# A change to a kernel

A Trainium2 kernel in raw Bass. Each change is traced through the code before it is run; then its result is given, and at the end why.

## The inputs

From the reference program:

~~~python
kernel_name = 'mk_adj_resnorm_d1_adj_r2_a086b0'
_drawn_inputs = setup_inputs
def setup_inputs(seed: int=0):
    np.random.seed(seed)
    _w = jnp.asarray
    def _rec_inputs():
        import jax
        import jax.numpy as jnp
        _gk = jax.random.key(seed)
        x = -0.0005963 + 1.001 * jax.random.normal(jax.random.fold_in(_gk, 1), (2048, 256), jnp.float32)
        _a = jax.random.bernoulli(jax.random.fold_in(_gk, 2), 0.00195312, (2048, 2048))
        _a = jnp.logical_or(_a, jnp.swapaxes(_a, -1, -2))
        _a = jnp.logical_or(_a, jnp.eye(2048, dtype=bool))
        _af = _a.astype(jnp.float32)
        adj = _af
        return (x, adj)
    x, adj = _rec_inputs()
    def _L0_gnn_setup():
        import jax, jax.numpy as jnp
        import numpy as np
        N = 3072
        D_IN = 256
        D_OUT = 256
        DENSITY = 0.005
        key = jax.random.key(seed)
        ks = jax.random.split(key, 12)
        x = jax.random.normal(ks[0], (N, D_IN), dtype=jnp.float32)
        adj_a = (jax.random.uniform(ks[1], (N, N)) < DENSITY).astype(jnp.float32)
        adj_b = (jax.random.uniform(ks[2], (N, N)) < DENSITY).astype(jnp.float32)
        W_sa = jax.random.normal(ks[3], (D_IN, D_OUT), dtype=jnp.float32) * (1.414 / np.sqrt(D_IN + D_OUT))
        a_sa = jax.random.normal(ks[4], (1, 2 * D_OUT), dtype=jnp.float32) * (1.414 / np.sqrt(1 + 2 * D_OUT))
        stdv = 1.0 / np.sqrt(D_OUT)
        W_gcnb = jax.random.uniform(ks[5], (D_IN, D_OUT), minval=-stdv, maxval=stdv, dtype=jnp.float32)
        b_gcnb = jax.random.uniform(ks[6], (D_OUT,), minval=-stdv, maxval=stdv, dtype=jnp.float32)
        s = 1.0 / np.sqrt(2 * D_IN)
        Wa = jax.random.uniform(ks[7], (1, 2 * D_IN), minval=-s, maxval=s, dtype=jnp.float32)
        ba = jax.random.uniform(ks[8], (1,), minval=-s, maxval=s, dtype=jnp.float32)
        Wb = jax.random.uniform(ks[9], (1, 2 * D_IN), minval=-s, maxval=s, dtype=jnp.float32)
        bb = jax.random.uniform(ks[10], (1,), minval=-s, maxval=s, dtype=jnp.float32)
        return {'x': x, 'adj_a': adj_a, 'adj_b': adj_b, 'W_sa': W_sa, 'a_sa': a_sa, 'W_gcnb': W_gcnb, 'b_gcnb': b_gcnb, 'Wa': Wa, 'ba': ba, 'Wb': Wb, 'bb': bb}
    _L0_gnn_all = _L0_gnn_setup()
    _L0_gnn_in = {k: v for k, v in _L0_gnn_all.items() if k in ('W_sa', 'a_sa', 'W_gcnb', 'b_gcnb', 'Wa', 'ba', 'Wb', 'bb')}
    del _L0_gnn_all
    return {'x': x, 'adj': adj, 'L0_gnn_W_sa': _L0_gnn_in['W_sa'], 'L0_gnn_a_sa': _L0_gnn_in['a_sa'], 'L0_gnn_W_gcnb': _L0_gnn_in['W_gcnb'], 'L0_gnn_b_gcnb': _L0_gnn_in['b_gcnb'], 'L0_gnn_Wa': _L0_gnn_in['Wa'], 'L0_gnn_ba': _L0_gnn_in['ba'], 'L0_gnn_Wb': _L0_gnn_in['Wb'], 'L0_gnn_bb': _L0_gnn_in['bb']}
def setup_inputs(seed=0):
    import zlib
    import numpy as np
    out = dict(_drawn_inputs(seed))
    spreads = {}
    factors = {'L0_gnn_a_sa': 2.97, 'L0_gnn_b_gcnb': 8.0, 'L0_gnn_Wa': 2.918}
    for name, (base, spread) in spreads.items():
        noise = np.random.default_rng([zlib.crc32(name.encode()), seed]).standard_normal(out[name].shape)
        drawn = base * np.exp(spread * noise) if base else spread * noise
        out[name] = jnp.asarray(drawn.astype(out[name].dtype))
    for name, factor in factors.items():
        out[name] = (out[name] * factor).astype(out[name].dtype)
    return out
~~~

## The kernel

This version passes the check below. Parts that the changes do not touch are left out, as marked.

~~~python
from contextlib import ExitStack
import concourse.bass as bass
from concourse import mybir
P = 128
ALU = mybir.AluOpType
ACT = mybir.ActivationFunctionType
F32 = mybir.dt.float32
F32R = mybir.dt.float32r
SLOPE = 0.01
EPS_ATTN = 1e-5
EPS_NORM = 1e-5
def gnn_layer(nc, x, adj, W_sa, a_sa, W_gcnb, b_gcnb, Wa, ba, Wb, bb, out):
    N, D = x.shape
    TILES = N // P
    KC = D // P
    QB = 4
    QPT = TILES // QB
    QUADS = TILES * QPT
    GT = 2
    QPG = GT * QPT
    GROUPS = TILES // GT
    BODY_TILES = 2 * GT
    BODY = BODY_TILES * QPT
    TURNS = TILES // BODY_TILES
    LOOK = 4
    PRO = 4
    PRO_TURNS = TILES // PRO
    XR = 2
    C_LR = D
    C_G = D + 2
    C_NBR = C_G + D
    C_OWN = C_NBR + 2
    WC = C_OWN + 2
    HN = D + 2
    GN = D + 2
    with ExitStack() as ctx:
        def sb(name, shape, dt=F32):
            return ctx.enter_context(nc.sbuf_tensor(name, shape, dt))
        def psum(name):
            return ctx.enter_context(nc.psum_tensor(name, [P, 512], F32))
        def sem(name):
            return ctx.enter_context(nc.semaphore(name))
        ident = sb("ident", [P, P])
        ident_r = sb("ident_r", [P, P], F32R)
        w_raw = sb("w_raw", [P, KC, WC])
        w_hi = sb("w_hi", [P, KC, WC], F32R)
        w_lo = sb("w_lo", [P, KC, WC], F32R)
# ... lines 48 to 50 left out
        bias_row = sb("bias_row", [P, D])
# ... lines 52 to 65 left out
        expo = sb("expo", [P, 2, TILES, GT * P])
        adjT = sb("adjT", [P, 4, QB * P], F32R)
        e_full = sb("e_full", [P, 2, QB * P])
        e_hi = sb("e_hi", [P, 4, QB * P], F32R)
        e_lo = sb("e_lo", [P, 4, QB * P], F32R)
        x_res = sb("x_res", [P, 2, D])
        row = sb("row", [P, 2, D])
        gates = sb("gates", [P, 2, 4])
        stats = sb("stats", [P, 2, 6])
        moments = sb("moments", [P, 2, 2])
        rstd = sb("rstd", [P, 2, 1])
        norm_consts = sb("norm_consts", [P, 2])
        tr = [psum(f"tr{i}") for i in range(4)]
        acc_e = [psum(f"acc_e{i}") for i in range(2)]
        acc_g = [psum(f"acc_g{i}") for i in range(2)]
        w_sa_in = sem("w_sa_in")
        a_in = sem("a_in")
        w_gcnb_in = sem("w_gcnb_in")
        gate_rows_in = sem("gate_rows_in")
        biases_in = sem("biases_in")
        x_loaded = [sem(f"x_loaded{i}") for i in range(XR)]
        adj_loaded = [sem(f"adj_loaded{i}") for i in range(2)]
        xres_loaded = [sem(f"xres_loaded{i}") for i in range(2)]
        stored = [sem(f"stored{i}") for i in range(2)]
        ident_zero = sem("ident_zero")
        ident_ready = sem("ident_ready")
        ident_r_ready = sem("ident_r_ready")
        zeros_ready = sem("zeros_ready")
        gate_cols_tr = sem("gate_cols_tr")
        score_w = sem("score_w")
        w_sa_hi = sem("w_sa_hi")
        w_sa_lo = sem("w_sa_lo")
        w_gcnb_hi = sem("w_gcnb_hi")
        w_gcnb_lo = sem("w_gcnb_lo")
# ... lines 100 to 109 left out
        h_lo_ready = sem("h_lo_ready")
# ... lines 111 to 115 left out
        sl_row_ready = sem("sl_row_ready")
# ... lines 117 to 133 left out
        g_scaled = sem("g_scaled")
        acc_used = sem("acc_used")
        bias_added = sem("bias_added")
        z_ready = sem("z_ready")
        z_tanh = sem("z_tanh")
# ... lines 139 to 147 left out
        x_pairs = x.rearrange("(n s p) d -> n p s d", s=2, p=P)
        x_rows = x.rearrange("(t p) d -> t p d", p=P)
        adj_rows = adj.rearrange("(t p) j -> t p j", p=P)
        out_rows = out.rearrange("(t p) d -> t p d", p=P)
        LOADED = 16
        BIASES = 3 * LOADED
        sl_banks = [tr[1], acc_e[1], acc_g[1], acc_e[1]]
        block = ctx.enter_context(nc.Block())
        def exists(it, n):
            return not isinstance(it, int) or BODY * it + n < QUADS
        def has_node_tile(it, s):
            return not isinstance(it, int) or PRO * it + s < TILES
        def run_node_tiles(eng, node_tile):
            for s in range(2):
                node_tile(0, s)
            with eng.Fori(0, PRO_TURNS - 1) as it:
                for s in range(2, 2 + PRO):
                    node_tile(it, s)
        def run_steps(eng, step, head_step):
            for n in range(QPG):
                head_step(n)
            with eng.Fori(0, TURNS - 1) as it:
                for n in range(QPG, QPG + BODY):
                    step(it, n)
            for n in range(QPG, BODY):
                step(TURNS - 1, n)
        @block.sync
        def _(sp):
            nc.sync.dma_start(x_in[:, 0], x_pairs[0]).then_inc(x_loaded[0], 16)
            nc.sync.dma_start(w_raw[:, :, 0:D], W_sa.rearrange("(k p) d -> p k d", p=P)).then_inc(w_sa_in, 16)
            nc.sync.dma_start(a_bcast[:], a_sa[0].partition_broadcast(P)).then_inc(a_in, 16)
            nc.sync.dma_start(w_raw[:, :, C_G:C_G + D],
                              W_gcnb.rearrange("(k p) d -> p k d", p=P)).then_inc(w_gcnb_in, 16)
            nc.sync.dma_start(gate_rows[0:2 * KC, :],
                              Wa.rearrange("o (c p) -> (o c) p", p=P)).then_inc(gate_rows_in, 16)
            nc.sync.dma_start(gate_rows[2 * KC:4 * KC, :],
                              Wb.rearrange("o (c p) -> (o c) p", p=P)).then_inc(gate_rows_in, 16)
            for s in range(1, XR):
                nc.sync.dma_start(x_in[:, s], x_pairs[s]).then_inc(x_loaded[s], 16)
            with sp.Fori(1, TILES // 2 // XR) as it:
                for s in range(XR):
                    sp.wait_ge(xT_tr, 2 * XR * it + 2 * s + 2 - 2 * XR)
                    nc.sync.dma_start(x_in[:, s], x_pairs[XR * it + s]).then_inc(x_loaded[s], 16)
            nc.sync.dma_start(bias_row[:], b_gcnb.partition_broadcast(P)).then_inc(biases_in, 16)
            nc.sync.dma_start(gate_bias[:, 0:1], ba.partition_broadcast(P)).then_inc(biases_in, 16)
            nc.sync.dma_start(gate_bias[:, 1:2], bb.partition_broadcast(P)).then_inc(biases_in, 16)
            for s in range(2):
                nc.sync.dma_start(x_res[:, s], x_rows[s]).then_inc(xres_loaded[s], 16)
            def store_row(t, s):
                sp.wait_ge(out_ready, t + 1)
                nc.sync.dma_start(out_rows[t], row[:, s]).then_inc(stored[s], 16)
            with sp.Fori(0, TILES // 2 - 1) as it:
                for s in range(2):
                    store_row(2 * it + s, s)
                    nc.sync.dma_start(x_res[:, s], x_rows[2 * it + s + 2]).then_inc(xres_loaded[s], 16)
            for s in range(2):
                store_row(TILES - 2 + s, s)
            for s in range(2):
                sp.wait_ge(stored[s], LOADED * TILES // 2)
        @block.gpsimd
        def _(pool):
            nc.gpsimd.memset(ident[:], 0.0).then_inc(ident_zero, 1)
            pool.wait_ge(ident_zero, 1)
            nc.gpsimd.affine_select(out=ident[:], in_=ident[:], compare_op=ALU.not_equal, fill=1.0, base=0,
                                    pattern=[[-1, P]], channel_multiplier=1).then_inc(ident_ready, 1)
            nc.gpsimd.memset(h_hi[:, :, D + 1:D + 2].bitcast(F32), 0.0).then_inc(zeros_ready, 1)
            nc.gpsimd.memset(h_lo[:, :, D + 1:D + 2].bitcast(F32), 0.0).then_inc(zeros_ready, 1)
            nc.gpsimd.memset(norm_consts[:, 0:1], EPS_NORM).then_inc(norm_consts_ready, 1)
            nc.gpsimd.memset(norm_consts[:, 1:2], -0.5).then_inc(norm_consts_ready, 1)
            pool.wait_ge(norm_consts_ready, 2)
            def load_adj(t, s):
                nc.gpsimd.dma_start(adj_in[:, s], adj_rows[t]).then_inc(adj_loaded[s], 16)
            def reload_adj(t, s):
                pool.wait_ge(adj_tr, QPT * t + QPT)
                load_adj(t + 2, s)
            def deviation(t, slot):
                pool.wait_ge(mom_ready, t + 1)
                nc.gpsimd.tensor_tensor(rstd[:, slot], moments[:, slot, 1:2], norm_consts[:, 0:1],
                                        ALU.add).then_inc(var_ready, 1)
                pool.wait_ge(var_ready, t + 1)
                nc.gpsimd.tensor_tensor(rstd[:, slot], rstd[:, slot], norm_consts[:, 1:2],
                                        ALU.pow).then_inc(rstd_ready, 1)
            def normalise(t, slot):
                deviation(t, slot)
                pool.wait_ge(rstd_ready, t + 1)
                pool.sem_inc(rstd_seen, 1)
                nc.gpsimd.tensor_scalar(row[:, slot], row[:, slot], moments[:, slot, 0:1], rstd[:, slot],
                                        ALU.subtract, ALU.mult).then_inc(out_ready, 1)
            pool.wait_ge(x_loaded[0], 2 * LOADED)
            load_adj(0, 0)
            pool.wait_ge(x_loaded[1], 2 * LOADED)
            load_adj(1, 1)
            for s in range(2):
                reload_adj(s, s)
            with pool.Fori(0, TILES // 2 - 2) as it:
                for s in range(2):
                    reload_adj(2 * it + s + 2, s)
                    normalise(2 * it + s, s)
            for t in range(TILES - 4, TILES - 1):
                normalise(t, t % 2)
            deviation(TILES - 1, (TILES - 1) % 2)
        @block.tensor
        def _(pe):
            def transpose_x(it, s):
                if s % 2 == 0:
                    pe.wait_ge(x_loaded[s // 2 % 2], LOADED * (it + s // PRO) + LOADED)
                if not (isinstance(it, int) and PRO * it + s < PRO):
                    pe.wait_ge(xT_lo_ready, PRO * it + s - PRO + 1)
                for k in range(KC):
                    last = nc.tensor.transpose(tr[s % PRO][:, k * P:(k + 1) * P],
                                               x_in[:, s // 2 % 2, s % 2, k * P:(k + 1) * P], ident[:])
                last.then_inc(xT_tr, 1)
            def project(it, s):
                pe.wait_ge(xT_hi_ready, PRO * it + s + 1)
                pe.wait_ge(xT_lo_ready, PRO * it + s + 1)
                first_use = isinstance(it, int) and PRO * it + s < 2
                for ps, lo_col, cols, bank_used, done in (
                        (acc_e[s % 2], 0, C_G, h_lo_ready, proj_e_done),
                        (acc_g[s % 2], C_G, WC - C_G, y_lo_ready, proj_g_done)):
                    if not first_use:
                        pe.wait_ge(bank_used, PRO * it + s - 1)
                    if first_use and s == 0 and ps is acc_e[0]:
                        for part in (w_sa_hi, w_sa_lo, score_w_lo):
                            pe.wait_ge(part, 1)
                    if first_use and s == 0 and ps is acc_g[0]:
                        for part in (w_gcnb_hi, w_gcnb_lo, gate_w_lo):
                            pe.wait_ge(part, 1)
                    terms = [(xt, w, k) for k in range(KC) for xt, w in ((xT_hi, w_hi), (xT_hi, w_lo), (xT_lo, w_hi))]
                    for n, (xt, w, k) in enumerate(terms):
# ... lines 277 to 285 left out
            def node_tile(it, s):
                if has_node_tile(it, s + 2):
                    transpose_x(it, s + 2)
                project(it, s)
            run_node_tiles(pe, node_tile)
            def spread_sl(c):
                for b in range(QB):
                    last = nc.tensor.transpose(sl_banks[c][:, b * P:(b + 1) * P],
                                               score_99[:, c * QB + b, 0:1].broadcast_to([P, P]), ident[:])
                last.then_inc(sl_tr, 1)
            def transpose_adj(it, n):
                tile, q = n // QPT, n % QPT
                if q == 0:
                    pe.wait_ge(adj_loaded[tile % 2], (LOADED * (BODY_TILES // 2)) * it + LOADED * (tile // 2 + 1))
                if not (isinstance(it, int) and BODY * it + n < 4):
                    pe.wait_ge(adjT_ready, BODY * it + n - 3)
                for b in range(QB):
                    j = (q * QB + b) * P
                    last = nc.tensor.transpose(tr[n % 4][:, b * P:(b + 1) * P].bitcast(F32R),
                                               adj_in[:, tile % 2, j:j + P], ident_r[:])
                last.then_inc(adj_tr, 1)
            def multiply_adj(it, n):
                tile, q = n // QPT, n % QPT
                ps_g = acc_g[tile % 2]
                if q == 0 and not (isinstance(it, int) and BODY_TILES * it + tile < 2):
                    pe.wait_ge(g_scaled, BODY_TILES * it + tile - 1)
                pe.wait_ge(adjT_ready, BODY * it + n + 1)
                for b in range(QB):
                    j = q * QB + b
                    blk = adjT[:, n % 4, b * P:(b + 1) * P]
                    nc.tensor.matmul(ps_g[:, 0:GN], blk, y_hi[:, j], start=(j == 0), stop=False)
                    last = nc.tensor.matmul(ps_g[:, 0:GN], blk, y_lo[:, j], start=False, stop=(j == TILES - 1))
                last.then_inc(adj_mm_done, 1)
            def multiply_e(it, n):
                tile, q = n // QPT, n % QPT
                ps_e = acc_e[tile % 2]
                if q == 0 and not (isinstance(it, int) and BODY_TILES * it + tile < 2):
                    pe.wait_ge(z_ready, BODY_TILES * it + tile - 1)
                pe.wait_ge(e_hi_ready, BODY * it + n + 1)
                for b in range(QB):
                    j = q * QB + b
                    blk = e_hi[:, n % 4, b * P:(b + 1) * P]
                    nc.tensor.matmul(ps_e[:, 0:HN], blk, h_hi[:, j], start=(j == 0), stop=False)
                    nc.tensor.matmul(ps_e[:, 0:HN], blk, h_lo[:, j], start=False, stop=False)
                pe.wait_ge(e_lo_ready, BODY * it + n + 1)
                for b in range(QB):
                    j = q * QB + b
                    last = nc.tensor.matmul(ps_e[:, 0:HN], e_lo[:, n % 4, b * P:(b + 1) * P], h_hi[:, j],
                                            start=False, stop=(j == TILES - 1))
                last.then_inc(mm_done, 1)
            pe.wait_ge(h_lo_ready, QB)
            spread_sl(0)
            pe.wait_ge(ident_r_ready, 1)
            transpose_adj(0, 0)
            project(PRO_TURNS - 1, PRO - 2)
            pe.wait_ge(sl_row_ready, 1)
            transpose_adj(0, 1)
            project(PRO_TURNS - 1, PRO - 1)
            for n in range(2, LOOK):
                transpose_adj(0, n)
            pe.wait_ge(y_lo_ready, TILES - 1)
            for n in range(QPT - 1):
                multiply_adj(0, n)
            pe.wait_ge(y_lo_ready, TILES)
            multiply_adj(0, QPT - 1)
            pe.wait_ge(h_lo_ready, TILES)
            spread_sl(1)
            spread_sl(2)
            pe.wait_ge(zeros_ready, 2)
            pe.wait_ge(scale_col_lo, 1)
            def head_step(n):
                transpose_adj(0, n + LOOK)
                if n == 1:
                    pe.wait_ge(sl_row_ready, 2)
                    spread_sl(3)
                if n == QPT - 1:
                    pe.wait_ge(sl_row_ready, TILES // QB)
                if n >= QPT - 1:
                    multiply_adj(0, n + 1)
                multiply_e(0, n)
            def step(it, n):
                if exists(it, n + LOOK):
                    transpose_adj(it, n + LOOK)
                if exists(it, n + 1):
                    multiply_adj(it, n + 1)
                multiply_e(it, n)
            run_steps(pe, step, head_step)
        @block.scalar
        def _(act):
            act.wait_ge(ident_ready, 1)
            nc.scalar.copy(ident_r[:], ident[:]).then_inc(ident_r_ready, 1)
            def split_x(it, s):
                act.wait_ge(xT_tr, PRO * it + s + 1)
                if not (isinstance(it, int) and PRO * it + s < PRO):
                    act.wait_ge(proj_g_done, PRO * it + s - PRO + 1)
                nc.scalar.copy(xT_hi[:, s % PRO], tr[s % PRO][:, 0:D]).then_inc(xT_hi_ready, 1)
            def take_h(it, s):
                t = PRO * it + s
                act.wait_ge(proj_e_done, PRO * it + s + 1)
                nc.scalar.activation(node_scale[:, bass.ds(t, 1), :], acc_e[s % 2][:, C_LR + 1:C_LR + 2].unsqueeze(1),
                                     ACT.Exp, scale=-SLOPE).then_inc(node_scale_ready, 1)
                act.wait_ge(node_scale_ready, PRO * it + s + 1)
                nc.scalar.mul(h_hi[:, bass.ds(t, 1), 0:D], acc_e[s % 2][:, 0:D].unsqueeze(1),
                              node_scale[:, bass.ds(t, 1), 0]).then_inc(h_hi_ready, 1)
            def take_y(it, s):
                act.wait_ge(proj_g_done, PRO * it + s + 1)
                nc.scalar.copy(y_hi[:, bass.ds(PRO * it + s, 1), :],
                               acc_g[s % 2][:, 0:GN].unsqueeze(1)).then_inc(y_hi_ready, 1)
            def node_tile(it, s):
                take_h(it, s)
                split_x(it, s + 2)
                take_y(it, s)
# ... lines 398 to 400 left out
            split_x(0, 1)
            act.wait_ge(w_gcnb_in, LOADED)
            nc.scalar.copy(w_hi[:, :, C_G:C_G + D], w_raw[:, :, C_G:C_G + D]).then_inc(w_gcnb_hi, 1)
            run_node_tiles(act, node_tile)
            def take_sl(c):
                act.wait_ge(sl_tr, c + 1)
                nc.scalar.copy(sl_row[:, c * QB * P:(c + 1) * QB * P], sl_banks[c][:]).then_inc(sl_row_ready, 1)
            def exponentiate(it, grp, q):
                act.wait_ge(expo_arg, 4 * QPT * it + 2 * (QPT * grp + q) + 2)
                buf = expo[:, grp % 2, QB * q:QB * (q + 1), :]
                nc.scalar.activation(buf, buf, ACT.Exp, scale=-1.0).then_inc(expo_ready, 1)
            def copy_adjT(it, n):
                act.wait_ge(adj_tr, BODY * it + n + 1)
                if not (isinstance(it, int) and BODY * it + n < 4):
                    act.wait_ge(adj_mm_done, BODY * it + n - 3)
                nc.scalar.copy(adjT[:, n % 4], tr[n % 4][:]).then_inc(adjT_ready, 1)
            def round_e(it, n):
                act.wait_ge(e_ready, BODY * it + n + 1)
                if not (isinstance(it, int) and BODY * it + n < 4):
                    act.wait_ge(mm_done, BODY * it + n - 3)
                nc.scalar.copy(e_hi[:, n % 4], e_full[:, n % 2]).then_inc(e_hi_ready, 1)
            def tanh_gates(it, tile):
                slot = tile % 2
                act.wait_ge(logit_ready, BODY_TILES * it + tile + 1)
                nc.scalar.activation(gates[:, slot, 0:2], gates[:, slot, 0:2], ACT.Tanh,
                                     scale=0.5).then_inc(gate_tanh, 1)
            def scale_g(it, tile):
                slot = tile % 2
                act.wait_ge(gate_ready, BODY_TILES * it + tile + 1)
                if not (isinstance(it, int) and BODY_TILES * it + tile < 2):
                    act.wait_ge(stored[slot], (LOADED * BODY_TILES // 2) * it + LOADED * (tile // 2))
                nc.scalar.mul(row[:, slot], acc_g[slot][:, 0:D], gates[:, slot, 1:2]).then_inc(g_scaled, 1)
            def tanh_z(it, tile):
                slot = tile % 2
                act.wait_ge(z_ready, BODY_TILES * it + tile + 1)
                nc.scalar.activation(row[:, slot], row[:, slot], ACT.Tanh, scale=0.5).then_inc(z_tanh, 1)
            take_sl(0)
            copy_adjT(0, 0)
            take_h(PRO_TURNS - 1, PRO - 2)
            take_y(PRO_TURNS - 1, PRO - 2)
            exponentiate(0, 0, 0)
            copy_adjT(0, 1)
            take_h(PRO_TURNS - 1, PRO - 1)
            nc.scalar.copy(h_hi[:, :, D], node_scale[:, :, 0]).then_inc(scale_col_hi, 1)
            take_y(PRO_TURNS - 1, PRO - 1)
            round_e(0, 0)
            copy_adjT(0, 2)
            exponentiate(0, 0, 1)
            copy_adjT(0, 3)
            round_e(0, 1)
            exponentiate(0, 0, 2)
            def step(it, n):
                if exists(it, n + 3) and not (isinstance(it, int) and BODY * it + n == 0):
                    copy_adjT(it, n + 3)
                if exists(it, n + 2):
                    round_e(it, n + 2)
                if n % 2 == 1 and exists(it, n + QPG):
                    exponentiate(it, n // QPG + 1, n % QPG // 2)
                tile, k = n // QPT, n % QPT
                if k == 0 and tile > 1:
                    tanh_z(it, tile - 2)
                if k == 0 and tile > 0:
                    tanh_gates(it, tile - 1)
                if k == 2 and tile > 0:
                    scale_g(it, tile - 1)
            def head_step(n):
                if n == 0:
                    exponentiate(0, 0, 3)
                step(0, n)
                if n + 1 < TILES // QB:
                    take_sl(n + 1)
                if n == 0:
                    nc.scalar.activation(row_eps[:], score_99[:, :, 0], ACT.Exp,
                                         scale=SLOPE / (1.0 - SLOPE)).then_inc(row_scale_exp, 1)
            run_steps(act, step, head_step)
            tanh_z(TURNS - 1, BODY_TILES - 2)
            tanh_gates(TURNS - 1, BODY_TILES - 1)
# ... lines 478 to 480 left out
        def _(dve):
            def split_x(it, s):
                dve.wait_ge(xT_hi_ready, PRO * it + s + 1)
                nc.vector.tensor_tensor(xT_lo[:, s % PRO], tr[s % PRO][:, 0:D], xT_hi[:, s % PRO].bitcast(F32),
                                        ALU.subtract).then_inc(xT_lo_ready, 1)
            def take_h(it, s):
                t = PRO * it + s
                dve.wait_ge(h_hi_ready, PRO * it + s + 1)
                nc.vector.tensor_scalar(score_99[:, bass.ds(t, 1), :], acc_e[s % 2][:, C_LR:C_LR + 2].unsqueeze(1),
                                        1.0 - SLOPE, None, ALU.mult)
                nc.vector.scalar_tensor_tensor(out=h_lo[:, bass.ds(t, 1), 0:D],
                                               in0=acc_e[s % 2][:, 0:D].unsqueeze(1),
                                               scalar=node_scale[:, bass.ds(t, 1), 0],
                                               in1=h_hi[:, bass.ds(t, 1), 0:D].bitcast(F32),
                                               op0=ALU.mult, op1=ALU.subtract).then_inc(h_lo_ready, 1)
            def take_y(it, s):
                t = PRO * it + s
                dve.wait_ge(y_hi_ready, PRO * it + s + 1)
                nc.vector.tensor_copy(own_logit[:, bass.ds(t, 1), :], acc_g[s % 2][:, GN:GN + 2].unsqueeze(1))
                nc.vector.tensor_tensor(y_lo[:, bass.ds(t, 1), :], acc_g[s % 2][:, 0:GN].unsqueeze(1),
                                        y_hi[:, bass.ds(t, 1), :].bitcast(F32), ALU.subtract).then_inc(y_lo_ready, 1)
            def node_tile(it, s):
                take_h(it, s)
                split_x(it, s + 2)
                take_y(it, s)
            split_x(0, 0)
            dve.wait_ge(w_sa_in, LOADED)
            dve.wait_ge(a_in, LOADED)
            for k in range(KC):
                for side in range(2):
                    nc.vector.tensor_tensor_reduce(
                        out=a_prod[:, 2 * k + side], in0=w_raw[:, k, 0:D], in1=a_bcast[:, side * D:(side + 1) * D],
                        scale=1.0, scalar=0.0, op0=ALU.mult, op1=ALU.add,
                        accum_out=w_raw[:, k, C_LR + side:C_LR + side + 1]).then_inc(score_w, 1)
            split_x(0, 1)
            dve.wait_ge(w_sa_hi, 1)
            nc.vector.tensor_tensor(w_lo[:, :, 0:D], w_raw[:, :, 0:D], w_hi[:, :, 0:D].bitcast(F32),
                                    ALU.subtract).then_inc(w_sa_lo, 1)
            dve.wait_ge(score_w, 2 * KC)
            nc.vector.tensor_copy(w_hi[:, :, C_LR:C_G], w_raw[:, :, C_LR:C_G]).then_inc(small_hi, 1)
            gate_cols = tr[3][:, 0:4 * KC].rearrange("p (b o k) -> p k o b", b=2, o=2)
            gate_w_hi = w_hi[:, :, C_NBR:C_NBR + 4].rearrange("p k (o b) -> p k o b", o=2)
            dve.wait_ge(gate_cols_tr, 1)
            nc.vector.tensor_copy(gate_w_hi, gate_cols).then_inc(small_hi, 1)
            dve.wait_ge(small_hi, 2)
            nc.vector.tensor_tensor(w_lo[:, :, C_LR:C_G], w_raw[:, :, C_LR:C_G], w_hi[:, :, C_LR:C_G].bitcast(F32),
                                    ALU.subtract).then_inc(score_w_lo, 1)
            nc.vector.tensor_tensor(w_lo[:, :, C_NBR:C_NBR + 4].rearrange("p k (o b) -> p k o b", o=2),
                                    gate_cols, gate_w_hi.bitcast(F32), ALU.subtract).then_inc(gate_w_lo, 1)
            dve.wait_ge(w_gcnb_hi, 1)
            nc.vector.tensor_tensor(w_lo[:, :, C_G:C_G + D], w_raw[:, :, C_G:C_G + D],
                                    w_hi[:, :, C_G:C_G + D].bitcast(F32), ALU.subtract).then_inc(w_gcnb_lo, 1)
            run_node_tiles(dve, node_tile)
            def exponents(it, grp, pair):
                start = (BODY_TILES * P) * it + GT * P * grp
                for j in (2 * pair, 2 * pair + 1):
                    last = nc.vector.tensor_scalar(expo[:, grp % 2, j], sl_row[:, bass.ds(start, GT * P)],
                                                   score_99[:, j, 1:2], 0.0, ALU.add, ALU.max)
                last.then_inc(expo_arg, 1)
            def mask_e(it, n):
                tile, q, grp = n // QPT, n % QPT, n // QPG
                dve.wait_ge(adjT_ready, BODY * it + n + 1)
                dve.wait_ge(expo_ready, 2 * QPT * it + QPT * grp + q + 1)
                if not (isinstance(it, int) and BODY * it + n < 2):
                    dve.wait_ge(e_lo_ready, BODY * it + n - 1)
                nc.vector.scalar_tensor_tensor(
                    out=e_full[:, n % 2].rearrange("p (b i) -> p b i", b=QB),
                    in0=adjT[:, n % 4].bitcast(F32).rearrange("p (b i) -> p b i", b=QB), scalar=0.0,
                    in1=expo[:, grp % 2, q * QB:(q + 1) * QB, (tile % GT) * P:(tile % GT + 1) * P],
                    op0=ALU.not_equal, op1=ALU.mult).then_inc(e_ready, 1)
            def rest_e(it, n):
                dve.wait_ge(e_hi_ready, BODY * it + n + 1)
                nc.vector.tensor_tensor(e_lo[:, n % 4], e_full[:, n % 2], e_hi[:, n % 4].bitcast(F32),
                                        ALU.subtract).then_inc(e_lo_ready, 1)
            def add_logits(it, tile):
                slot = tile % 2
                dve.wait_ge(adj_mm_done, BODY * it + QPT * (tile + 1))
                nc.vector.tensor_tensor(gates[:, slot, 0:2].unsqueeze(1), acc_g[slot][:, D:D + 2].unsqueeze(1),
                                        own_logit[:, bass.ds(BODY_TILES * it + tile, 1), :],
                                        ALU.add).then_inc(logit_ready, 1)
            def make_gates(it, tile):
                gate = gates[:, tile % 2]
                dve.wait_ge(gate_tanh, BODY_TILES * it + tile + 1)
                nc.vector.tensor_scalar(gate[:, 0:2], gate[:, 0:2], 0.5, 0.5, ALU.mult, ALU.add).then_inc(gate_ready, 1)
            def make_coef(it, tile):
                slot, done = tile % 2, BODY_TILES * it + tile + 1
                gate = gates[:, slot]
                dve.wait_ge(mm_done, BODY * it + QPT * (tile + 1))
                nc.vector.tensor_tensor(gate[:, 2:3], acc_e[slot][:, D:D + 1],
                                        row_eps[:, bass.ds(BODY_TILES * it + tile, 1)], ALU.add).then_inc(den_ready, 1)
                dve.wait_ge(den_ready, done)
                nc.vector.reciprocal(gate[:, 2:3], gate[:, 2:3]).then_inc(den_inv_ready, 1)
                dve.wait_ge(den_inv_ready, done)
                dve.wait_ge(gate_ready, done)
                nc.vector.tensor_tensor(gate[:, 3:4], gate[:, 2:3], gate[:, 0:1], ALU.mult).then_inc(coef_ready, 1)
            def add_bias(it, tile):
                slot, done = tile % 2, BODY_TILES * it + tile + 1
                dve.wait_ge(g_scaled, done)
                nc.vector.scalar_tensor_tensor(out=row[:, slot], in0=bias_row[:], scalar=gates[:, slot, 1:2],
                                               in1=row[:, slot], op0=ALU.mult, op1=ALU.add).then_inc(bias_added, 1)
            def add_attention(it, tile):
                slot, done = tile % 2, BODY_TILES * it + tile + 1
                dve.wait_ge(coef_ready, done)
                dve.wait_ge(bias_added, done)
                nc.vector.scalar_tensor_tensor(out=row[:, slot], in0=acc_e[slot][:, 0:D], scalar=gates[:, slot, 3:4],
                                               in1=row[:, slot], op0=ALU.mult, op1=ALU.add).then_inc(z_ready, 1)
            def add_residual(it, tile):
                slot, done = tile % 2, BODY_TILES * it + tile + 1
                r = row[:, slot]
                dve.wait_ge(z_tanh, done)
                dve.wait_ge(xres_loaded[slot], (LOADED * BODY_TILES // 2) * it + LOADED * (tile // 2 + 1))
                nc.vector.scalar_tensor_tensor(out=r, in0=r, scalar=0.5, in1=x_res[:, slot],
                                               op0=ALU.mult, op1=ALU.add).then_inc(y_ready, 1)
                dve.wait_ge(y_ready, done)
                nc.vector.bn_stats(stats[:, slot], r).then_inc(stats_ready, 1)
                dve.wait_ge(stats_ready, done)
                dve.sem_inc(stats_seen, 1)
                nc.vector.bn_aggr(moments[:, slot], stats[:, slot]).then_inc(mom_ready, 1)
            def first_exponents(q):
                for pair in (2 * q, 2 * q + 1):
                    exponents(0, 0, pair)
            dve.wait_ge(h_lo_ready, TILES - 2)
            dve.wait_ge(sl_row_ready, 1)
            first_exponents(0)
            take_h(PRO_TURNS - 1, PRO - 2)
            take_y(PRO_TURNS - 1, PRO - 2)
            first_exponents(1)
            mask_e(0, 0)
            take_h(PRO_TURNS - 1, PRO - 1)
            dve.wait_ge(scale_col_hi, 1)
            nc.vector.tensor_tensor(h_lo[:, :, D], node_scale[:, :, 0], h_hi[:, :, D].bitcast(F32),
                                    ALU.subtract).then_inc(scale_col_lo, 1)
            take_y(PRO_TURNS - 1, PRO - 1)
            rest_e(0, 0)
            first_exponents(2)
            mask_e(0, 1)
            rest_e(0, 1)
            dve.wait_ge(h_lo_ready, TILES)
            first_exponents(3)
            mask_e(0, 2)
            def step(it, n):
                if exists(it, n + QPG):
                    dve.wait_ge(e_ready, BODY * it + n + 3)
                    exponents(it, n // QPG + 1, n % QPG)
                if exists(it, n + 3):
                    mask_e(it, n + 3)
                if exists(it, n + 2):
                    rest_e(it, n + 2)
                tile, k = n // QPT, n % QPT
                if k == 1 and tile > 0:
                    make_gates(it, tile - 1)
                if k == 1 and tile > 1:
                    add_residual(it, tile - 2)
                if k == 2 and tile > 0:
                    make_coef(it, tile - 1)
                if k == 3 and tile > 0:
                    add_bias(it, tile - 1)
                    add_attention(it, tile - 1)
                if k == 3:
                    add_logits(it, tile)
            def head_step(n):
                if n == 2:
                    dve.wait_ge(y_lo_ready, TILES)
                    dve.wait_ge(biases_in, BIASES)
                    for b in range(2):
                        nc.vector.tensor_scalar(own_logit[:, :, b], own_logit[:, :, b], gate_bias[:, b:b + 1], None,
                                                ALU.add).then_inc(cols_ready, 1)
                    dve.wait_ge(row_scale_exp, 1)
                    nc.vector.tensor_scalar(row_eps[:], row_eps[:], EPS_ATTN, None, ALU.mult).then_inc(cols_ready, 1)
                if n == 3:
                    dve.wait_ge(cols_ready, 3)
                    dve.wait_ge(sl_row_ready, TILES // QB)
                step(0, n)
            run_steps(dve, step, head_step)
            add_residual(TURNS - 1, BODY_TILES - 2)
            last = (TURNS - 1, BODY_TILES - 1)
            make_gates(*last)
            add_bias(*last)
            make_coef(*last)
            add_attention(*last)
            add_residual(*last)
            slot = last[1] % 2
            dve.wait_ge(rstd_ready, TILES)
            nc.vector.tensor_scalar(row[:, slot], row[:, slot], moments[:, slot, 0:1], rstd[:, slot],
                                    ALU.subtract, ALU.mult).then_inc(out_ready, 1)
_INS = ['x', 'adj', 'L0_gnn_W_sa', 'L0_gnn_a_sa', 'L0_gnn_W_gcnb', 'L0_gnn_b_gcnb',
        'L0_gnn_Wa', 'L0_gnn_ba', 'L0_gnn_Wb', 'L0_gnn_bb']
_OUTS = [((2048, 256), 'float32')]
def kernel(**inputs):
    import numpy as _np
# ... lines 671 to 675 left out
    for name in _INS:
        a = _np.ascontiguousarray(inputs[name])
        arrays[f"in_{name}_dram"] = a
        args.append(nc.dram_tensor(f"in_{name}_dram", a.shape, _mybir.dt.from_np(a.dtype), kind="ExternalInput").ap())
    for i, (shape, dtype) in enumerate(_OUTS):
        dt = _mybir.dt.from_np(_np.dtype(dtype))
        args.append(nc.dram_tensor(f"out_{i}_dram", shape, dt, kind="ExternalOutput").ap())
# ... lines 683 to 686 left out
~~~

## The check

Each version is built for the chip and then run in the instruction-level simulator with its race detector on. The run must end, and the outputs must be finite and agree with the reference within bounds. A version can fail by a data race, a semaphore race, a deadlock, NaN or inf, wrong values, a read of memory that it has not written, or a refusal by the build. The simulator fills memory that was never written with NaN and refuses most reads of bytes that still belong to an earlier tile.

## Change 1, to the kernel above

~~~diff
--- before.py
+++ after.py
@@ -69,7 +69,7 @@
         e_hi = sb("e_hi", [P, 4, QB * P], F32R)
         e_lo = sb("e_lo", [P, 4, QB * P], F32R)
         x_res = sb("x_res", [P, 2, D])
-        row = sb("row", [P, 2, D])
+        row = sb("row", [P, BODY_TILES, D])
         gates = sb("gates", [P, 2, 4])
         stats = sb("stats", [P, 2, 6])
         moments = sb("moments", [P, 2, 2])
@@ -86,7 +86,7 @@
         x_loaded = [sem(f"x_loaded{i}") for i in range(XR)]
         adj_loaded = [sem(f"adj_loaded{i}") for i in range(2)]
         xres_loaded = [sem(f"xres_loaded{i}") for i in range(2)]
-        stored = [sem(f"stored{i}") for i in range(2)]
+        stored = [sem(f"stored{i}") for i in range(BODY_TILES)]
         ident_zero = sem("ident_zero")
         ident_ready = sem("ident_ready")
         ident_r_ready = sem("ident_r_ready")
@@ -151,7 +151,7 @@
         out_rows = out.rearrange("(t p) d -> t p d", p=P)
         LOADED = 16
         BIASES = 3 * LOADED
-        sl_banks = [tr[1], acc_e[1], acc_g[1], acc_e[1]]
+        sl_banks = [tr[1], acc_e[1], acc_e[1], acc_e[1]]
         block = ctx.enter_context(nc.Block())
         def exists(it, n):
             return not isinstance(it, int) or BODY * it + n < QUADS
@@ -196,14 +196,18 @@
             def store_row(t, s):
                 sp.wait_ge(out_ready, t + 1)
                 nc.sync.dma_start(out_rows[t], row[:, s]).then_inc(stored[s], 16)
-            with sp.Fori(0, TILES // 2 - 1) as it:
-                for s in range(2):
-                    store_row(2 * it + s, s)
-                    nc.sync.dma_start(x_res[:, s], x_rows[2 * it + s + 2]).then_inc(xres_loaded[s], 16)
-            for s in range(2):
-                store_row(TILES - 2 + s, s)
-            for s in range(2):
-                sp.wait_ge(stored[s], LOADED * TILES // 2)
+            def load_x_res(t, s):
+                nc.sync.dma_start(x_res[:, s % 2], x_rows[t]).then_inc(xres_loaded[s % 2], 16)
+            with sp.Fori(0, TURNS - 1) as it:
+                for s in range(BODY_TILES):
+                    store_row(BODY_TILES * it + s, s)
+                    load_x_res(BODY_TILES * it + s + 2, s)
+            for s in range(BODY_TILES):
+                store_row(TILES - BODY_TILES + s, s)
+                if s < BODY_TILES - 2:
+                    load_x_res(TILES - BODY_TILES + s + 2, s)
+            for s in range(BODY_TILES):
+                sp.wait_ge(stored[s], LOADED * TURNS)
         @block.gpsimd
         def _(pool):
             nc.gpsimd.memset(ident[:], 0.0).then_inc(ident_zero, 1)
@@ -227,24 +231,28 @@
                 pool.wait_ge(var_ready, t + 1)
                 nc.gpsimd.tensor_tensor(rstd[:, slot], rstd[:, slot], norm_consts[:, 1:2],
                                         ALU.pow).then_inc(rstd_ready, 1)
-            def normalise(t, slot):
+            def normalise(t, s):
+                slot = s % 2
                 deviation(t, slot)
                 pool.wait_ge(rstd_ready, t + 1)
                 pool.sem_inc(rstd_seen, 1)
-                nc.gpsimd.tensor_scalar(row[:, slot], row[:, slot], moments[:, slot, 0:1], rstd[:, slot],
+                nc.gpsimd.tensor_scalar(row[:, s], row[:, s], moments[:, slot, 0:1], rstd[:, slot],
                                         ALU.subtract, ALU.mult).then_inc(out_ready, 1)
+            pool.wait_ge(w_gcnb_hi, 1)
+            nc.gpsimd.tensor_tensor(w_lo[:, :, C_G:C_G + D], w_raw[:, :, C_G:C_G + D],
+                                    w_hi[:, :, C_G:C_G + D].bitcast(F32), ALU.subtract).then_inc(w_gcnb_lo, 1)
             pool.wait_ge(x_loaded[0], 2 * LOADED)
             load_adj(0, 0)
             pool.wait_ge(x_loaded[1], 2 * LOADED)
             load_adj(1, 1)
             for s in range(2):
                 reload_adj(s, s)
-            with pool.Fori(0, TILES // 2 - 2) as it:
-                for s in range(2):
-                    reload_adj(2 * it + s + 2, s)
-                    normalise(2 * it + s, s)
-            for t in range(TILES - 4, TILES - 1):
-                normalise(t, t % 2)
+            with pool.Fori(0, TURNS - 1) as it:
+                for s in range(BODY_TILES):
+                    reload_adj(BODY_TILES * it + s + 2, s % 2)
+                    normalise(BODY_TILES * it + s, s)
+            for s in range(BODY_TILES - 1):
+                normalise(TILES - BODY_TILES + s, s)
             deviation(TILES - 1, (TILES - 1) % 2)
         @block.tensor
         def _(pe):
@@ -346,19 +354,18 @@
             pe.wait_ge(y_lo_ready, TILES - 1)
             for n in range(QPT - 1):
                 multiply_adj(0, n)
+            pe.wait_ge(h_lo_ready, TILES)
+            spread_sl(1)
             pe.wait_ge(y_lo_ready, TILES)
             multiply_adj(0, QPT - 1)
-            pe.wait_ge(h_lo_ready, TILES)
-            spread_sl(1)
-            spread_sl(2)
             pe.wait_ge(zeros_ready, 2)
             pe.wait_ge(scale_col_lo, 1)
             def head_step(n):
                 transpose_adj(0, n + LOOK)
-                if n == 1:
-                    pe.wait_ge(sl_row_ready, 2)
-                    spread_sl(3)
-                if n == QPT - 1:
+                if n in (1, 3):
+                    pe.wait_ge(sl_row_ready, (n + 1) // 2 + 1)
+                    spread_sl((n + 1) // 2 + 1)
+                if n == QPT:
                     pe.wait_ge(sl_row_ready, TILES // QB)
                 if n >= QPT - 1:
                     multiply_adj(0, n + 1)
@@ -427,28 +434,29 @@
             def scale_g(it, tile):
                 slot = tile % 2
                 act.wait_ge(gate_ready, BODY_TILES * it + tile + 1)
-                if not (isinstance(it, int) and BODY_TILES * it + tile < 2):
-                    act.wait_ge(stored[slot], (LOADED * BODY_TILES // 2) * it + LOADED * (tile // 2))
-                nc.scalar.mul(row[:, slot], acc_g[slot][:, 0:D], gates[:, slot, 1:2]).then_inc(g_scaled, 1)
+                if not (isinstance(it, int) and BODY_TILES * it + tile < BODY_TILES):
+                    act.wait_ge(stored[tile % BODY_TILES], LOADED * it + LOADED * (tile // BODY_TILES))
+                nc.scalar.mul(row[:, tile % BODY_TILES], acc_g[slot][:, 0:D], gates[:, slot, 1:2]).then_inc(g_scaled, 1)
             def tanh_z(it, tile):
-                slot = tile % 2
                 act.wait_ge(z_ready, BODY_TILES * it + tile + 1)
-                nc.scalar.activation(row[:, slot], row[:, slot], ACT.Tanh, scale=0.5).then_inc(z_tanh, 1)
+                r = row[:, tile % BODY_TILES]
+                nc.scalar.activation(r, r, ACT.Tanh, scale=0.5).then_inc(z_tanh, 1)
             take_sl(0)
             copy_adjT(0, 0)
             take_h(PRO_TURNS - 1, PRO - 2)
             take_y(PRO_TURNS - 1, PRO - 2)
-            exponentiate(0, 0, 0)
             copy_adjT(0, 1)
             take_h(PRO_TURNS - 1, PRO - 1)
             nc.scalar.copy(h_hi[:, :, D], node_scale[:, :, 0]).then_inc(scale_col_hi, 1)
+            exponentiate(0, 0, 0)
             take_y(PRO_TURNS - 1, PRO - 1)
+            copy_adjT(0, 2)
+            copy_adjT(0, 3)
             round_e(0, 0)
-            copy_adjT(0, 2)
             exponentiate(0, 0, 1)
-            copy_adjT(0, 3)
+            exponentiate(0, 0, 2)
             round_e(0, 1)
-            exponentiate(0, 0, 2)
+            take_sl(1)
             def step(it, n):
                 if exists(it, n + 3) and not (isinstance(it, int) and BODY * it + n == 0):
                     copy_adjT(it, n + 3)
@@ -467,8 +475,8 @@
                 if n == 0:
                     exponentiate(0, 0, 3)
                 step(0, n)
-                if n + 1 < TILES // QB:
-                    take_sl(n + 1)
+                if n in (1, 3):
+                    take_sl((n + 1) // 2 + 1)
                 if n == 0:
                     nc.scalar.activation(row_eps[:], score_99[:, :, 0], ACT.Exp,
                                          scale=SLOPE / (1.0 - SLOPE)).then_inc(row_scale_exp, 1)
@@ -512,7 +520,6 @@
                         out=a_prod[:, 2 * k + side], in0=w_raw[:, k, 0:D], in1=a_bcast[:, side * D:(side + 1) * D],
                         scale=1.0, scalar=0.0, op0=ALU.mult, op1=ALU.add,
                         accum_out=w_raw[:, k, C_LR + side:C_LR + side + 1]).then_inc(score_w, 1)
-            split_x(0, 1)
             dve.wait_ge(w_sa_hi, 1)
             nc.vector.tensor_tensor(w_lo[:, :, 0:D], w_raw[:, :, 0:D], w_hi[:, :, 0:D].bitcast(F32),
                                     ALU.subtract).then_inc(w_sa_lo, 1)
@@ -527,9 +534,7 @@
                                     ALU.subtract).then_inc(score_w_lo, 1)
             nc.vector.tensor_tensor(w_lo[:, :, C_NBR:C_NBR + 4].rearrange("p k (o b) -> p k o b", o=2),
                                     gate_cols, gate_w_hi.bitcast(F32), ALU.subtract).then_inc(gate_w_lo, 1)
-            dve.wait_ge(w_gcnb_hi, 1)
-            nc.vector.tensor_tensor(w_lo[:, :, C_G:C_G + D], w_raw[:, :, C_G:C_G + D],
-                                    w_hi[:, :, C_G:C_G + D].bitcast(F32), ALU.subtract).then_inc(w_gcnb_lo, 1)
+            split_x(0, 1)
             run_node_tiles(dve, node_tile)
             def exponents(it, grp, pair):
                 start = (BODY_TILES * P) * it + GT * P * grp
@@ -576,17 +581,19 @@
             def add_bias(it, tile):
                 slot, done = tile % 2, BODY_TILES * it + tile + 1
                 dve.wait_ge(g_scaled, done)
-                nc.vector.scalar_tensor_tensor(out=row[:, slot], in0=bias_row[:], scalar=gates[:, slot, 1:2],
-                                               in1=row[:, slot], op0=ALU.mult, op1=ALU.add).then_inc(bias_added, 1)
+                r = row[:, tile % BODY_TILES]
+                nc.vector.scalar_tensor_tensor(out=r, in0=bias_row[:], scalar=gates[:, slot, 1:2], in1=r,
+                                               op0=ALU.mult, op1=ALU.add).then_inc(bias_added, 1)
             def add_attention(it, tile):
                 slot, done = tile % 2, BODY_TILES * it + tile + 1
                 dve.wait_ge(coef_ready, done)
                 dve.wait_ge(bias_added, done)
-                nc.vector.scalar_tensor_tensor(out=row[:, slot], in0=acc_e[slot][:, 0:D], scalar=gates[:, slot, 3:4],
-                                               in1=row[:, slot], op0=ALU.mult, op1=ALU.add).then_inc(z_ready, 1)
+                r = row[:, tile % BODY_TILES]
+                nc.vector.scalar_tensor_tensor(out=r, in0=acc_e[slot][:, 0:D], scalar=gates[:, slot, 3:4], in1=r,
+                                               op0=ALU.mult, op1=ALU.add).then_inc(z_ready, 1)
             def add_residual(it, tile):
                 slot, done = tile % 2, BODY_TILES * it + tile + 1
-                r = row[:, slot]
+                r = row[:, tile % BODY_TILES]
                 dve.wait_ge(z_tanh, done)
                 dve.wait_ge(xres_loaded[slot], (LOADED * BODY_TILES // 2) * it + LOADED * (tile // 2 + 1))
                 nc.vector.scalar_tensor_tensor(out=r, in0=r, scalar=0.5, in1=x_res[:, slot],
@@ -604,19 +611,19 @@
             first_exponents(0)
             take_h(PRO_TURNS - 1, PRO - 2)
             take_y(PRO_TURNS - 1, PRO - 2)
-            first_exponents(1)
-            mask_e(0, 0)
             take_h(PRO_TURNS - 1, PRO - 1)
             dve.wait_ge(scale_col_hi, 1)
             nc.vector.tensor_tensor(h_lo[:, :, D], node_scale[:, :, 0], h_hi[:, :, D].bitcast(F32),
                                     ALU.subtract).then_inc(scale_col_lo, 1)
+            first_exponents(1)
             take_y(PRO_TURNS - 1, PRO - 1)
+            mask_e(0, 0)
+            first_exponents(2)
             rest_e(0, 0)
-            first_exponents(2)
             mask_e(0, 1)
-            rest_e(0, 1)
             dve.wait_ge(h_lo_ready, TILES)
             first_exponents(3)
+            rest_e(0, 1)
             mask_e(0, 2)
             def step(it, n):
                 if exists(it, n + QPG):
@@ -659,9 +666,9 @@
             make_coef(*last)
             add_attention(*last)
             add_residual(*last)
-            slot = last[1] % 2
+            slot, r = last[1] % 2, row[:, last[1]]
             dve.wait_ge(rstd_ready, TILES)
-            nc.vector.tensor_scalar(row[:, slot], row[:, slot], moments[:, slot, 0:1], rstd[:, slot],
+            nc.vector.tensor_scalar(r, r, moments[:, slot, 0:1], rstd[:, slot],
                                     ALU.subtract, ALU.mult).then_inc(out_ready, 1)
 _INS = ['x', 'adj', 'L0_gnn_W_sa', 'L0_gnn_a_sa', 'L0_gnn_W_gcnb', 'L0_gnn_b_gcnb',
         'L0_gnn_Wa', 'L0_gnn_ba', 'L0_gnn_Wb', 'L0_gnn_bb']
~~~

### Trace

1. The diff, hunk by hunk:
- `row` grows from 2 to 4 slots of D=256 fp32.
- `stored` becomes 4 semaphores.
- `sl_banks[2]` changes from `acc_g[1]` to `acc_e[1]`.
- SP: the store loop runs over 4 row slots, and `x_res` stays at 2.
- Pool: `normalise` splits row slot `s` from `slot = s % 2`. The `w_lo` G-column subtraction arrives from the Vector queue. The loop is `Fori(0, TURNS - 1)`.
- PE: `spread_sl(1)` moves before `multiply_adj(0, 3)`. Chunks 2 and 3 move to head steps 1 and 3. The full `sl_row_ready` wait moves to n=4.
- ACT: row slots are `tile % 4`. The prologue is reordered and gains `take_sl(1)`. `take_sl(2)` and `take_sl(3)` come after head steps 1 and 3.
- DVE: `split_x(0, 1)` is later, the G subtraction is removed, the prologue is reordered, and row slots are `tile % 4`.

2. Constants: TILES=16, QPT=4, QPG=8, BODY_TILES=4, BODY=16, TURNS=4, and TILES // QB = 4. The growth of `row` is 2 KiB per partition; the full SBUF total is partly hidden by omitted lines.

3. Stores. For tile 4, slot 0, `scale_g` is called in head n=22 style, that is it=0, tile=4. It waits `stored[0]` >= 16*0 + 16*(4//4) = 16, the store of tile 0. In turn it=1, tile=7 gives `stored[3]` >= 16 + 16 = 32, the stores of tiles 3 and 7, before tile 11 is written. The last case, it=3 and tile=3, gives `stored[3]` >= 48, the stores of tiles 3, 7 and 11. The final SP wait is 16*4 = 64 per slot, and each slot gets 4 stores. These counts close.

4. `x_res`. The SP loop loads tiles 2..13 in three turns and the tail loads 14 and 15 at s=0,1. Each reload follows `out_ready` >= t+1, after `add_residual(t)` read that slot. Total per slot is 8 loads, matching the last threshold 32*3 + 16*2 = 128.

5. Pool normalisation. The loop covers t=0..11 with adjacency reloads up to tile 15 (t+2 with t up to 13). The tail covers 12..14, then `deviation(15)`. The DVE end uses `row[:, 3]` with moments slot 1. Tile 15 is slot 3, so these agree.

6. The moved subtraction. Pool reads `w_raw` and `w_hi`, both in SBUF, after `w_gcnb_hi` >= 1. ACT raised that after `w_gcnb_in`. PE still waits `w_gcnb_lo`. No PSUM operand is involved, so the Trainium skill's ban on GpSimd in PSUM is not met. ACT reaches that copy after `split_x(0, 1)`, which needs only PE's transpose, so no cycle arises here.

7. Later `split_x(0, 1)` on DVE. Does PE need `xT_lo_ready` 2 before `gate_w_lo`? `project(0, 0)` needs only 1, plus the weight semaphores; `transpose_x(0, 2)` has PRO*it+s = 2 < 4 and no `xT_lo_ready` wait. `transpose_x(0, 3)` into `tr[3]` follows `project(0, 0)`, whose `gate_w_lo` wait covers the last gate read of `tr[3]`. This closes on the printed waits.

8. Banks of the spread. `spread_sl(1)` writes `acc_e[1]` after `h_lo_ready` >= 16, the last DVE read of tile 15. `spread_sl(2)` waits `sl_row_ready` >= 2, and `spread_sl(3)` waits >= 3, so each previous copy out has completed. `multiply_e(0, 4)`, the first attention matmul in `acc_e[1]`, follows the wait for 4. `multiply_adj(0, 4)` writes `acc_g[1]` after `y_lo_ready` >= 16. The banks are covered.

9. Prologue progress.
- DVE gives `expo_arg` 2 and then does tiles 14 and 15. It next gives 4, `mask_e(0, 0)`, 6, `rest_e(0, 0)`, `mask_e(0, 1)`, 8, `rest_e(0, 1)` and `mask_e(0, 2)`.
- ACT needs 2, then `e_ready` 1, 4, 6, `e_ready` 2, `sl_tr` 2, and 8 at head n=0.
- `rest_e(0, 0)` needs `e_hi_ready` 1, from `round_e(0, 0)`, which ACT reaches before needing 4. `mask_e(0, 1)` needs `expo_ready` 2, from the exponential after 4, already given. `sl_tr` 2 needs PE at `spread_sl(1)`, behind `adjT_ready` 3 and `h_lo_ready` 16, both already made. The prologue progresses.

10. Head steps on DVE. `exponents` increments `expo_arg` once per call. Four `first_exponents` of two calls give 8. Steps n=0,1,2 give 9, 10, 11. The masks there reach quad 5, so `e_ready` is 6.

11. Head steps on ACT. n=1: `exponentiate(0, 1, 0)` needs 2*(4+0)+2 = 10, which DVE gives at n=1; then `take_sl(2)` raises `sl_row_ready` to 3. n=2: `copy_adjT(0, 5)` and `round_e(0, 4)`. n=3: `copy_adjT(0, 6)`, `round_e(0, 5)` needing `e_ready` 6, then, n being odd and `exists(0, 11)`, `exponentiate(0, 1, 1)`. That waits `expo_arg` >= 2*(4+1)+2 = 12. Only afterwards does the new line `if n in (1, 3): take_sl((n + 1) // 2 + 1)` reach `take_sl(3)`.

12. Who gives `expo_arg` 12? The twelfth `exponents` call is in DVE `step(0, 3)`. Before it, the unchanged `head_step` at n=3 runs `dve.wait_ge(sl_row_ready, TILES // QB)`, which is 4. The fourth increment of `sl_row_ready` is `take_sl(3)`, on ACT behind the wait for 12. So DVE holds at `sl_row_ready` = 3 of 4, and ACT holds at `expo_arg` = 11 of 12.

13. Could another engine break it? PE can issue `spread_sl(3)` on `sl_row_ready` 3 and raise `sl_tr` to 4, but only ACT copies it. In the printed code `sl_row_ready` is incremented only by `take_sl` and `expo_arg` only by `exponents`. In the earlier code `take_sl(3)` came at ACT n=2, ahead of the n=3 exponential, so there the count 4 was reachable. The wait cycle is new.

14. Weighing. The row slots, stores, moved subtraction and bank reuse close. The ACT/DVE cycle in head step 3 is independent of timing and comes before any row is written, so nothing in the later slot rotation is met first. The forecast is a deadlock with `sl_row_ready` at 3 and `expo_arg` at 11. Omitted lines (including parts of `project`) are not relied on.

Verdict before the run: it deadlocks (chance of passing: 3 in 100).

### Result

The version deadlocked.

~~~text
DeadlockException: Deadlock detected!
simulate(): machine quiescent with 7 timeline(s) still parked — deadlock:
  Core 0: ACT waits for DVE, DVE waits for ACT.
  The program has branches, so an instruction said to be still to come may never run.
  Core 0: ACT is stuck at I-1685 (Activation, kernel.py:418): expo_arg (Sem144) is 11 and must be >= 12. DVE I-2257 (TensorScalarPtr, kernel.py:542) would add 1, but comes 2 instructions after I-2255, where DVE is stuck; 20 more instructions would add to it.
  Core 0: DVE is stuck at I-2255 (EventSemaphore, just before kernel.py:542): sl_row_ready (Sem141) is 3 and must be >= 4. ACT I-1687 (TensorCopy, kernel.py:414) would add 1, but comes 1 instruction after I-1685, where ACT is stuck.
  Core 0: PE is stuck at I-656 (EventSemaphore, just before kernel.py:324): sl_row_ready (Sem141) is 3 and must be >= 4. ACT I-1687 (TensorCopy, kernel.py:414) would add 1, but comes 1 instruction after I-1685, where ACT is stuck.
  Core 0: SP is stuck at I-2833 (FusedRegOps, just before kernel.py:198): out_ready (Sem172) is 0 and must be >= 1. PL I-211 (TensorScalarPtr, kernel.py:239) would add 1, but comes 6 instructions after I-2840, where PL is stuck; 7 more instructions would add to it.
  Core 0: PL is stuck at I-2840 (FusedRegOps, just before kernel.py:223): adj_tr (Sem146) is 9 and must be >= 12. PE I-683 (Matmult, kernel.py:312) would add 1, but comes 24 instructions after I-656, where PE is stuck; 22 more instructions would add to it.
~~~

## Trying a fix

Steps 11 and 12 found it: ACT I-1685 is the exponential at `expo_arg` 11 of 12, and DVE I-2255 the head wait at `sl_row_ready` 3 of 4. PE I-656 is held by the same missing fourth copy. Moving `take_sl(3)` behind `step(0, 3)` set it off.

~~~diff
--- before.py
+++ after.py
@@ -657,4 +657,5 @@
                 if n == 3:
                     dve.wait_ge(cols_ready, 3)
+                if n == QPT:
                     dve.wait_ge(sl_row_ready, TILES // QB)
                 step(0, n)
~~~

DVE now gives `expo_arg` 12 in head step 3 before it waits for four copies. Head steps read only `sl_row` columns 256 to 511, in chunk 0; chunk 1 is first read at n=8, after the moved wait. `spread_sl(3)` needs only count 3, so `take_sl(3)` can finish. The remaining risk is a fault in the row rotation over four slots, which the deadlock hid, though its store counts close; omitted lines also leave some doubt. Chance of passing: 91 in 100.

The patched version passed the check.

The pass confirms that the ACT and DVE cycle is gone and that the simulator meets no second fault; the patched version was not run on a chip. The patch cures the fault and gives up no part of the change: the wait stays ahead of the first read of chunk 1. Calling `take_sl(3)` ahead of ACT's `step(0, 3)` would also break the cycle, but would take back part of the reordering.

## Why change 1 failed

Each queue meets its waits in program order, so a wait cannot be ended by an increment that stands behind it in a cycle of such waits; this is in the code. The Trainium skill's page on PSUM gives ScalarE and VectorE queues as strict FIFO, so a chip would hang too. Before the change, the last copy of `sl_row` stood ahead of ACT's head step 3, which protected DVE's early wait.

The trace in hindsight. The forecast of the trace was right, and steps 10 to 13 decided it.

Step 3, "head n=22 style", is false: the head covers n=0..7, and n=22 is in the first loop trip. Step 3, "it=1, tile=7", is false: the loop calls `scale_g` with tiles 1 to 4, so tile 11 comes from it=2, tile=3, with the same threshold 32. Step 9, "does tiles 14 and 15. It next gives 4", is false: `take_y` of tile 15 follows `first_exponents(1)`.

Step 3's it=3, tile=3 call and part of step 6's ACT order rest on left-out lines. The patched version's pass supports the closures on row slots, stores and banks in the simulator.

To carry over. When a producer step is moved later on one in-order queue, list every wait for its count on the other queues. Check that nothing the producer now waits for stands behind one of those waits, directly or through a further queue.
